# Sign convention of the row-maximum parts in both attention layers: the constant rows of the key stack, and the GpSimd and VectorE sequences that split the maximum into three bf16 parts

A Trainium2 kernel in raw Bass, reviewed for correctness before it was run.

## The reference

~~~python
import numpy as np
import jax
import jax.numpy as jnp
def _softmax(x, axis=-1):
    return jax.nn.softmax(x, axis=axis)
def _gelu(x):
    return jax.nn.gelu(x, approximate=True)
def _silu(x):
    return jax.nn.silu(x)
def _sigmoid(x):
    return jax.nn.sigmoid(x)
def _layernorm(x, axis=-1, eps=1e-05):
    m = jnp.mean(x, axis=axis, keepdims=True)
    v = jnp.var(x, axis=axis, keepdims=True)
    return (x - m) / jnp.sqrt(v + eps)
def _scatter_add(tgt, idx, src, axis=0):
    return tgt.at[idx].add(src)
def _segment_sum(src, seg, n):
    return jax.ops.segment_sum(src, seg, n)
kernel_name = 'mk_recurrent_d2_jaxref_r8_bce96d'
def setup_inputs(seed: int=0):
    np.random.seed(seed)
    _w = jnp.asarray
    def _L0_attn_setup():
        import jax, jax.numpy as jnp
        import numpy as np
        D_MODEL = 128
        N_HEADS = 16
        D_HEAD = D_MODEL // N_HEADS
        RPE_HIDDEN = 32
        def _rpe_bias(T, w1, b1, w2, b2):
            pos = jnp.arange(T, dtype=jnp.float32)
            rel = pos[:, None] - pos[None, :]
            rel = jnp.sign(rel) * jnp.log1p(jnp.abs(rel))
            h = jax.nn.relu(rel[..., None] * w1[0] + b1)
            bias = h @ w2 + b2
            return jnp.transpose(bias, (2, 0, 1))
        key = jax.random.key(seed)
        ks = jax.random.split(key, 8)
        B, T = (2, 256)
        s = lambda fan_in: 1.0 / np.sqrt(fan_in)
        return {'x': jax.random.normal(ks[0], (B, T, D_MODEL), dtype=jnp.float32), 'w_qkv': jax.random.uniform(ks[1], (D_MODEL, 3 * D_MODEL), jnp.float32, -s(D_MODEL), s(D_MODEL)), 'b_qkv': jnp.zeros((3 * D_MODEL,), jnp.float32), 'w_out': jax.random.uniform(ks[2], (D_MODEL, D_MODEL), jnp.float32, -s(D_MODEL), s(D_MODEL)), 'b_out': jnp.zeros((D_MODEL,), jnp.float32), 'w1_rpe': jax.random.uniform(ks[3], (1, RPE_HIDDEN), jnp.float32, -1.0, 1.0), 'b1_rpe': jax.random.uniform(ks[4], (RPE_HIDDEN,), jnp.float32, -1.0, 1.0), 'w2_rpe': jax.random.uniform(ks[5], (RPE_HIDDEN, N_HEADS), jnp.float32, -s(RPE_HIDDEN), s(RPE_HIDDEN)), 'b2_rpe': jnp.zeros((N_HEADS,), jnp.float32)}
    _L0_attn_in = _L0_attn_setup()
    def _L0_ffn_setup():
        import jax, jax.numpy as jnp
        import numpy as np
        ALPHA = 1.702
        LIMIT = 7.0
        TOP_K = 2
        key = jax.random.key(seed)
        ks = jax.random.split(key, 4)
        B, S, H, E, I = (2, 128, 128, 8, 256)
        return {'hidden_states': jax.random.normal(ks[0], (B, S, H), jnp.float32), 'router_weight': jax.random.normal(ks[1], (E, H), jnp.float32), 'router_bias': jnp.zeros((E,), jnp.float32), 'gate_up_proj': jax.random.normal(ks[2], (E, H, 2 * I), jnp.float32) * 0.02, 'gate_up_bias': jnp.zeros((E, 2 * I), jnp.float32), 'down_proj': jax.random.normal(ks[3], (E, I, H), jnp.float32) * 0.02, 'down_bias': jnp.zeros((E, H), jnp.float32)}
    _L0_ffn_in = _L0_ffn_setup()
    def _L1_attn_setup():
        import jax, jax.numpy as jnp
        import numpy as np
        B, S, D, H = (2, 256, 128, 16)
        HD = D // H
        key = jax.random.key(seed)
        ks = jax.random.split(key, 5)
        x = jax.random.normal(ks[0], (B, S, D), dtype=jnp.float32)
        qk_w = jax.random.normal(ks[1], (D, 2 * D), dtype=jnp.float32) * 0.02
        qk_b = jnp.zeros((2 * D,), dtype=jnp.float32)
        v_w = jax.random.normal(ks[2], (D, D), dtype=jnp.float32) * 0.02
        cproj_w = jax.random.normal(ks[3], (D, D), dtype=jnp.float32) * 0.02
        resid_gain = jnp.ones((1, H, 1, 1), dtype=jnp.float32)
        skip_gain = jnp.ones((1, H, 1, 1), dtype=jnp.float32)
        centre_gain = jnp.ones((1, H, 1, 1), dtype=jnp.float32)
        return {'x': x, 'qk_w': qk_w, 'qk_b': qk_b, 'v_w': v_w, 'cproj_w': cproj_w, 'resid_gain': resid_gain, 'skip_gain': skip_gain, 'centre_gain': centre_gain}
    _L1_attn_in = _L1_attn_setup()
    def _L1_ffn_setup():
        import jax, jax.numpy as jnp
        import numpy as np
        key = jax.random.key(seed)
        k1, k2, k3, k4, k5 = jax.random.split(key, 5)
        d_in, d_out, r = (128, 128, 32)
        x = jax.random.normal(k1, (8, 1024, d_in), dtype=jnp.float32)
        W = jax.random.normal(k2, (d_out, d_in), dtype=jnp.float32) * (1.0 / np.sqrt(d_in))
        b = jax.random.normal(k3, (d_out,), dtype=jnp.float32) * 0.01
        V_r = jax.random.normal(k4, (d_in, r), dtype=jnp.float32) * (1.0 / np.sqrt(d_in))
        C = jax.random.normal(k5, (d_out, r), dtype=jnp.float32) * (1.0 / np.sqrt(r))
        return {'x': x, 'W': W, 'b': b, 'V_r': V_r, 'C': C}
    _L1_ffn_in = _L1_ffn_setup()
    _d = {'L0_attn_x': _L0_attn_in['x'], 'L0_attn_w_qkv': _L0_attn_in['w_qkv'], 'L0_attn_b_qkv': _L0_attn_in['b_qkv'], 'L0_attn_w_out': _L0_attn_in['w_out'], 'L0_attn_b_out': _L0_attn_in['b_out'], 'L0_attn_w1_rpe': _L0_attn_in['w1_rpe'], 'L0_attn_b1_rpe': _L0_attn_in['b1_rpe'], 'L0_attn_w2_rpe': _L0_attn_in['w2_rpe'], 'L0_attn_b2_rpe': _L0_attn_in['b2_rpe'], 'L0_ffn_router_weight': _L0_ffn_in['router_weight'], 'L0_ffn_router_bias': _L0_ffn_in['router_bias'], 'L0_ffn_gate_up_proj': _L0_ffn_in['gate_up_proj'], 'L0_ffn_gate_up_bias': _L0_ffn_in['gate_up_bias'], 'L0_ffn_down_proj': _L0_ffn_in['down_proj'], 'L0_ffn_down_bias': _L0_ffn_in['down_bias'], 'L1_attn_qk_w': _L1_attn_in['qk_w'], 'L1_attn_qk_b': _L1_attn_in['qk_b'], 'L1_attn_v_w': _L1_attn_in['v_w'], 'L1_attn_cproj_w': _L1_attn_in['cproj_w'], 'L1_attn_resid_gain': _L1_attn_in['resid_gain'], 'L1_attn_skip_gain': _L1_attn_in['skip_gain'], 'L1_attn_centre_gain': _L1_attn_in['centre_gain'], 'L1_ffn_W': _L1_ffn_in['W'], 'L1_ffn_b': _L1_ffn_in['b'], 'L1_ffn_V_r': _L1_ffn_in['V_r'], 'L1_ffn_C': _L1_ffn_in['C']}
    _x0 = _d['L0_attn_x']
    _d['L0_attn_x'] = jax.random.normal(jax.random.fold_in(jax.random.key(seed), 1), (16, 256, 128), dtype=_x0.dtype)
    del _x0
    return _d
def reference(L0_attn_x, L0_attn_w_qkv, L0_attn_b_qkv, L0_attn_w_out, L0_attn_b_out, L0_attn_w1_rpe, L0_attn_b1_rpe, L0_attn_w2_rpe, L0_attn_b2_rpe, L0_ffn_router_weight, L0_ffn_router_bias, L0_ffn_gate_up_proj, L0_ffn_gate_up_bias, L0_ffn_down_proj, L0_ffn_down_bias, L1_attn_qk_w, L1_attn_qk_b, L1_attn_v_w, L1_attn_cproj_w, L1_attn_resid_gain, L1_attn_skip_gain, L1_attn_centre_gain, L1_ffn_W, L1_ffn_b, L1_ffn_V_r, L1_ffn_C):
    def _L0_attn_ref(x, w_qkv, b_qkv, w_out, b_out, w1_rpe, b1_rpe, w2_rpe, b2_rpe):
        import jax, jax.numpy as jnp
        import numpy as np
        D_MODEL = 128
        N_HEADS = 16
        D_HEAD = D_MODEL // N_HEADS
        RPE_HIDDEN = 32
        def _rpe_bias(T, w1, b1, w2, b2):
            pos = jnp.arange(T, dtype=jnp.float32)
            rel = pos[:, None] - pos[None, :]
            rel = jnp.sign(rel) * jnp.log1p(jnp.abs(rel))
            h = jax.nn.relu(rel[..., None] * w1[0] + b1)
            bias = h @ w2 + b2
            return jnp.transpose(bias, (2, 0, 1))
        B, T, C = x.shape
        qkv = x @ w_qkv + b_qkv
        q, k, v = jnp.split(qkv, 3, axis=-1)
        def heads(t):
            return jnp.transpose(t.reshape(B, T, N_HEADS, D_HEAD), (0, 2, 1, 3))
        q, k, v = (heads(q), heads(k), heads(v))
        scores = jnp.einsum('bhtd,bhsd->bhts', q, k) / np.sqrt(D_HEAD)
        scores = scores + _rpe_bias(T, w1_rpe, b1_rpe, w2_rpe, b2_rpe)[None]
        attn = jax.nn.softmax(scores, axis=-1)
        out = jnp.einsum('bhts,bhsd->bhtd', attn, v)
        out = jnp.transpose(out, (0, 2, 1, 3)).reshape(B, T, C)
        return out @ w_out + b_out
    def _L0_ffn_ref(hidden_states, router_weight, router_bias, gate_up_proj, gate_up_bias, down_proj, down_bias):
        import jax, jax.numpy as jnp
        import numpy as np
        ALPHA = 1.702
        LIMIT = 7.0
        TOP_K = 2
        B, S, H = hidden_states.shape
        E, _, two_I = gate_up_proj.shape
        I = two_I // 2
        flat = hidden_states.reshape(B * S, H)
        logits = flat @ router_weight.T + router_bias
        scores = jax.nn.softmax(logits, axis=-1)
        topk_w, topk_idx = jax.lax.top_k(scores, TOP_K)
        gu = jnp.einsum('th,ehn->ten', flat, gate_up_proj) + gate_up_bias
        gate = jnp.minimum(gu[..., :I], LIMIT)
        up = jnp.clip(gu[..., I:], -LIMIT, LIMIT)
        glu = gate * jax.nn.sigmoid(gate * ALPHA)
        act = (up + 1.0) * glu
        down = jnp.einsum('tei,eih->teh', act, down_proj) + down_bias
        gathered = jnp.take_along_axis(down, topk_idx[:, :, None], axis=1)
        out = (gathered * topk_w[:, :, None]).sum(axis=1)
        return out.reshape(B, S, H)
    def _L1_attn_ref(x, qk_w, qk_b, v_w, cproj_w, resid_gain, skip_gain, centre_gain):
        import jax, jax.numpy as jnp
        import numpy as np
        B, S, D, H = (2, 256, 128, 16)
        HD = D // H
        b, s, d = x.shape
        h, hd = (H, d // H)
        qk = x @ qk_w + qk_b
        q, k = jnp.split(qk, 2, axis=-1)
        v = x @ v_w
        q = q.reshape(b, s, h, hd).transpose(0, 2, 1, 3)
        k = k.reshape(b, s, h, hd).transpose(0, 2, 1, 3)
        v = v.reshape(b, s, h, hd).transpose(0, 2, 1, 3)
        scores = jnp.einsum('bhqd,bhkd->bhqk', q, k) / jnp.sqrt(jnp.float32(hd))
        causal = jnp.tril(jnp.ones((s, s), dtype=bool))
        neg = jnp.finfo(scores.dtype).min
        scores = jnp.where(causal, scores, neg)
        attn = jax.nn.softmax(scores, axis=-1)
        row = jnp.arange(1, s + 1, dtype=jnp.float32)
        uniform = jnp.tril(jnp.ones((s, s), dtype=jnp.float32) / row[:, None])
        eye = jnp.eye(s, dtype=jnp.float32)
        new_attn = resid_gain * attn + skip_gain * eye[None, None] - centre_gain * uniform[None, None]
        out = jnp.einsum('bhqk,bhkd->bhqd', new_attn, v)
        out = out.transpose(0, 2, 1, 3).reshape(b, s, d)
        out = out @ cproj_w
        return out
    def _L1_ffn_ref(x, W, b, V_r, C):
        import jax, jax.numpy as jnp
        import numpy as np
        base = jnp.einsum('bsd,od->bso', x, W) + b
        correction = jnp.einsum('bsr,or->bso', jnp.einsum('bsd,dr->bsr', x, V_r), C)
        return base + correction
    x = L0_attn_x
    xn = _layernorm(x, axis=-1)
    s = _L0_attn_ref(xn, L0_attn_w_qkv, L0_attn_b_qkv, L0_attn_w_out, L0_attn_b_out, L0_attn_w1_rpe, L0_attn_b1_rpe, L0_attn_w2_rpe, L0_attn_b2_rpe)
    g = _silu(_L0_ffn_ref(xn, L0_ffn_router_weight, L0_ffn_router_bias, L0_ffn_gate_up_proj, L0_ffn_gate_up_bias, L0_ffn_down_proj, L0_ffn_down_bias))
    x = x + s * g
    xn = _layernorm(x, axis=-1)
    s = _L1_attn_ref(xn, L1_attn_qk_w, L1_attn_qk_b, L1_attn_v_w, L1_attn_cproj_w, L1_attn_resid_gain, L1_attn_skip_gain, L1_attn_centre_gain)
    g = _silu(_L1_ffn_ref(xn, L1_ffn_W, L1_ffn_b, L1_ffn_V_r, L1_ffn_C))
    x = x + s * g
    return x
_drawn_inputs = setup_inputs
def setup_inputs(seed=0):
    import zlib
    import numpy as np
    out = dict(_drawn_inputs(seed))
    spreads = {'L0_attn_b_qkv': (0.0, 0.8),
     'L0_attn_b_out': (0.0, 0.8),
     'L0_attn_b2_rpe': (0.0, 2.0),
     'L0_ffn_router_bias': (0.0, 0.8),
     'L0_ffn_gate_up_bias': (0.0, 0.8),
     'L0_ffn_down_bias': (0.0, 0.8),
     'L1_attn_qk_b': (0.0, 2.0),
     'L1_attn_resid_gain': (1.0, 0.6),
     'L1_attn_skip_gain': (1.0, 0.6),
     'L1_attn_centre_gain': (1.0, 0.6)}
    factors = {'L0_attn_w_qkv': 8.0,
     'L0_attn_w_out': 8.0,
     'L0_attn_w1_rpe': 8.0,
     'L0_attn_b1_rpe': 8.0,
     'L0_attn_w2_rpe': 8.0,
     'L0_ffn_router_weight': 8.0,
     'L0_ffn_gate_up_proj': 8.0,
     'L0_ffn_down_proj': 8.0,
     'L1_attn_qk_w': 64.0,
     'L1_ffn_b': 200.0,
     'L1_attn_v_w': 8.0,
     'L1_attn_cproj_w': 8.0,
     'L1_ffn_W': 8.0,
     'L1_ffn_V_r': 8.0,
     'L1_ffn_C': 8.0}
    for name, (base, spread) in spreads.items():
        noise = np.random.default_rng([zlib.crc32(name.encode()), seed]).standard_normal(out[name].shape)
        drawn = base * np.exp(spread * noise) if base else spread * noise
        out[name] = jnp.asarray(drawn.astype(out[name].dtype))
    for name, factor in factors.items():
        out[name] = (out[name] * factor).astype(out[name].dtype)
    return out
~~~

## The kernel before

This version passed the check below.

Parts that the change does not touch are left out, as marked.

~~~python
from contextlib import ExitStack
import concourse.bass as bass
from concourse import mybir
ALU = mybir.AluOpType
ACT = mybir.ActivationFunctionType
F32 = mybir.dt.float32
BF16 = mybir.dt.bfloat16
U32 = mybir.dt.uint32
I32 = mybir.dt.int32
AX = mybir.AxisListType
P = 128
B, T, D = 16, 256, 128
H, HD = 16, 8
Q4 = 4
NT = B * T // P
E, I = 8, 256
TOPK = 2
G = 8
SLOT_TILES = NT * TOPK + E
BIASES = 5 * E + 1
FLIGHT = 8
SPARE = FLIGHT * P
RPE = 32
RANK = 32
ALPHA, LIMIT = 1.702, 7.0
EPS = 1e-5
QSCALE = float(HD) ** -0.5
NEG = -1.0e30
PARTS = 3
PAIRS = 6
PART_ROWS = ((slice(0, 3), slice(3, 5), slice(5, 6)), (slice(1, 6, 2), slice(0, 5, 4), slice(2, 3)))
PART_DMAS = 6
QROWS = PAIRS * HD
MROW = 96
REL = 512
TAB = 384
C_EYE, C_MA, C_MB = 0, P, 2 * P
C_UT = 3 * P
C_RANK = C_UT + T + P
C_FLIP = C_RANK + E
C_BEFORE = C_FLIP + 128
C_TILES = C_BEFORE + 128
C_ROWS = C_TILES + NT + SLOT_TILES
C_SPARE = C_ROWS + NT
C_ALL = C_SPARE + FLIGHT
W_LOADS, R_LOADS = 14, 5
PAIR_OF_ONES = float.fromhex("0x1.007f00p+0")
class Step:
    def __init__(self, k, J=0, period=3, count=B):
        self.k, self.J, self.period, self.count = k, J, period, count
    def n(self, d=0):
        return self.k + d + self.period * self.J
    def turn(self, d=0):
        return (self.k + d) // self.period + self.J
    def has(self, d=0):
        return 0 <= self.k + d < self.count
    def buf(self, d=0):
        return (self.k + d) % self.period
class Shared:
    pass
def build(nc, x_in, w_qkv, b_qkv, w_out, b_out, w1_rpe, b1_rpe, w2_rpe, b2_rpe, router_w, router_b,
          gu_w, gu_b, down_w, down_b, qk_w, qk_b, v_w, cproj_w, resid, skip, centre, f_w, f_b, f_v, f_c,
          consts, rel, out):
    with ExitStack() as ctx:
        def sb(name, shape, dt=F32):
            return ctx.enter_context(nc.sbuf_tensor(name, shape, dt))
        def sem(name):
            return ctx.enter_context(nc.semaphore(name))
        v = Shared()
        v.sem = sem
        v.x_in, v.w_qkv, v.b_qkv, v.w_out, v.b_out, v.w1_rpe = x_in, w_qkv, b_qkv, w_out, b_out, w1_rpe
# ... lines 72 to 75 left out
        v.ps = ctx.enter_context(nc.psum_tensor("ps", [P, 8, 512], F32))
# ... lines 77 to 81 left out
        v.qs = sb("qs", [P, 3, H, T], BF16)
        v.ks = sb("ks", [P, 3, H, T], BF16)
        v.tabB = sb("tabB", [P, H, TAB])
        v.tabA = sb("tabA", [P, H, TAB], BF16)
        v.vpad = sb("vpad", [P, 3, 8, 160])
        v.onespad = sb("onespad", [P, 4, 32])
        v.cst = sb("cst", [P, C_ALL])
        v.eyeb = sb("eyeb", [P, P], BF16)
# ... lines 90 to 114 left out
        v.mx = sb("mx", [P, 3, 2, H])
        v.mres = sb("mres", [P, H, 2])
        v.m3 = sb("m3", [P, PARTS, H, 2], BF16)
        v.mT = sb("mT", [PARTS * 2 * H, P], BF16)
        v.rden = sb("rden", [P, T])
# ... lines 120 to 125 left out
        v.wgu = v.qs[:, 1:3].rearrange("p b h t -> p (b h t)").bitcast(F32).rearrange("p (e n) -> p e n", e=E)
        v.wdn = v.ks[:, 1].rearrange("p h t -> p (h t)").bitcast(F32).rearrange("p (e c n) -> p e c n", e=E, c=2)
        v.biases = v.tabA[:].rearrange("p h u -> p (h u)")[:, 0:BIASES * P]
        v.w_load, v.b_zero, v.b_load = sem("ex_weights"), sem("ex_bias_zero"), sem("ex_biases")
        v.squares = v.probs[:, 6:8, :].rearrange("p a b -> p (a b)").rearrange("p (t d) -> p t d", d=D)
        v.scratch = v.probs[:, 0:6, :].rearrange("p a b -> p (a b)")
        v.bias_f = nc.dram_tensor("bias_f", (H, REL), F32, kind="Internal")
        v.bias_r = nc.dram_tensor("bias_r", (H, REL), BF16, kind="Internal")
        v.parts_d = nc.dram_tensor("parts_d", (3, 2, PAIRS, P, T), BF16, kind="Internal")
        v.bias3_d = nc.dram_tensor("bias3_d", (PARTS, BIASES, P), BF16, kind="Internal")
        v.slots_in = nc.dram_tensor("slots_in", (SLOT_TILES * P, D + 2), F32, kind="Internal")
        v.mixed = nc.dram_tensor("mixed", (SPARE + TOPK * B * T, D), F32, kind="Internal")
# ... lines 138 to 142 left out
def setup(nc, v):
# ... lines 144 to 169 left out
    NB = H * TAB // 512
# ... lines 171 to 183 left out
    small_cp = sem("su_small_cp")
    zeroed = sem("su_zeroed")
    ln, sq, rs = sem("su_ln"), sem("su_sq"), sem("su_rs")
    tr, trc, lg = sem("su_tr"), sem("su_trc"), sem("su_lg")
# ... lines 188 to 192 left out
    with nc.Block() as block:
        def small_weights(dve):
            dve.wait_ge(small_mm, 1)
            nc.vector.tensor_scalar(v.cols[:, 0:1], ps[:, 2, 0:1], QSCALE, None, ALU.mult).then_inc(small_cp, 1)
            nc.vector.tensor_copy(v.cols[:, 1:3], ps[:, 2, 1:3]).then_inc(small_cp, 1)
            nc.vector.tensor_scalar(v.cols[:, 3:4], ps[:, 2, 3:4], QSCALE, None, ALU.mult).then_inc(small_cp, 1)
            nc.vector.tensor_copy(v.cols[:, 4:6], ps[:, 2, 4:6]).then_inc(small_cp, 1)
            nc.vector.tensor_copy(fvT, ps[0:RANK, 2, 128:256]).then_inc(small_cp, 1)
# ... lines 201 to 207 left out
        def routing(dve, meanwhile):
# ... lines 209 to 226 left out
            step(nc.vector.tensor_tensor(L, ps[:, 7, 0:NT * E].rearrange("p (t e) -> p t e", e=E),
                                         v.rb[:].unsqueeze(1).broadcast_to([P, NT, E]), ALU.add))
            pick(L, m1, one1)
            step(nc.vector.scalar_tensor_tensor(L2, one1, -3.0e38, L, ALU.mult, ALU.add))
            pick(L2, m2, one2)
            nc.vector.tensor_tensor(both, one1, one2, ALU.add).then_inc(chosen, 1)
            nc.vector.tensor_tensor(ew, L, wide(m1), ALU.subtract).then_inc(chosen, 1)
            nc.vector.tensor_tensor(gap, m2, m1, ALU.subtract).then_inc(chosen, 1)
            meanwhile(dve)
            dve.wait_ge(counted, 1)
            run = L2
            for e in range(E):
                step(nc.vector.tensor_tensor_scan(run[:, :, e], ones128[:, 0:NT], ps[:, 1, e:NT * E:E], 0.0, ALU.mult, ALU.add))
            step(nc.vector.tensor_copy(cnt, run[:, NT - 1, :]))
            more = cand.rearrange("p t e -> p (t e)").rearrange("p (e t) -> p e t", e=E)
            step(nc.vector.tensor_tensor(more, cnt.unsqueeze(2).broadcast_to([P, E, NT]),
                                         cst[:, C_TILES:C_TILES + NT].unsqueeze(1).broadcast_to([P, E, NT]), ALU.is_gt))
            step(nc.vector.tensor_reduce(tiles, more, AX.X, ALU.add))
            step(nc.vector.tensor_tensor_scan(ends, ones128[:, 0:E], tiles, 0.0, ALU.mult, ALU.add))
            step(nc.vector.tensor_tensor(tiles, ends, tiles, ALU.subtract))
            step(nc.vector.tensor_tensor(run, run, ps[:, 1, 0:NT * E].rearrange("p (t e) -> p t e", e=E), ALU.subtract))
            step(nc.vector.tensor_tensor(run, run, ps[:, 0, 0:NT * E].rearrange("p (t e) -> p t e", e=E), ALU.add))
            step(nc.vector.scalar_tensor_tensor(run, tiles.unsqueeze(1).broadcast_to([P, NT, E]), float(P), run,
                                                ALU.mult, ALU.add))
            for k, hot in enumerate((one1, one2)):
                step(nc.vector.tensor_tensor(cand, hot, run, ALU.mult))
                step(nc.vector.tensor_reduce(m1, cand, AX.X, ALU.add))
                step(nc.vector.tensor_copy(v.place[:, k, :], m1))
                step(nc.vector.tensor_scalar(v.rowid[:, k, :], cst[:, C_ROWS:C_SPARE], float(k * B * T), None, ALU.add))
            own = one1.rearrange("p t e -> p (t e)")[0:1, 0:SLOT_TILES]
            step(nc.vector.tensor_scalar(own, cst[0:1, C_TILES + NT:C_ROWS], ends[0:1, 0:1], None, ALU.is_ge))
            for e in range(1, E - 1):
                step(nc.vector.scalar_tensor_tensor(own, cst[0:1, C_TILES + NT:C_ROWS], ends[0:1, e:e + 1], own,
                                                    ALU.is_ge, ALU.add))
            step(nc.vector.tensor_copy(v.owner[:], own))
            dve.wait_ge(ex, 2)
            step(nc.vector.tensor_reduce(m2, ew, AX.X, ALU.add))
            step(nc.vector.reciprocal(v.wt[:, 0, :], m2))
            step(nc.vector.tensor_tensor(v.wt[:, 1, :], v.wt[:, 0, :], gap, ALU.mult))
        @block.sync
        def _(sp):
# ... lines 268 to 305 left out
            sp.dma_start(v.bias_r[:, :], brv).then_inc(bias_st, 16)
            sp.dma_start(v.bias_f[:, :], bfw).then_inc(bias_st, 16)
            sp.wait_ge(bias_st, 32)
            for i, src in enumerate((v.bias_r, v.bias_f)):
                sp.dma_start((v.tabA, v.tabB)[i][:], bass.AP(src, 1, [[1, P], [REL, H], [1, TAB]])).then_inc(tab_ld[i], 16)
            sp.wait_ge(eb_parts, 6)
            sp.dma_start(v.bias3_d[:].rearrange("c r n -> r c n"), b3[:]).then_inc(eb_load, 16)
            sp.wait_ge(eb_load, 64)
            sp.dma_start(v.slots_in[:, :].rearrange("(t p) d -> p t d", p=P),
                         zero.unsqueeze(1).broadcast_to([P, SLOT_TILES, D + 2])).then_inc(eb_load, 16)
            sp.wait_ge(c_load, 16 * 3)
            sp.dma_start(v.share, v.consts[0, C_UT:C_UT + T].partition_broadcast(P)).then_inc(eb_load, 16)
            sp.wait_ge(eb_load, 96)
        @block.gpsimd
        def _(pool):
            for buf in range(3):
                nc.gpsimd.memset(v.qs[:, buf].bitcast(F32), 0.0).then_inc(zeroed, 1)
                nc.gpsimd.memset(v.ks[:, buf].bitcast(F32), 0.0).then_inc(zeroed, 1)
            nc.gpsimd.memset(v.vpad[:], 0.0).then_inc(zeroed, 1)
            nc.gpsimd.memset(v.onespad[:], 0.0).then_inc(zeroed, 1)
            pool.wait_ge(zeroed, 8)
            for i in range(4):
                nc.gpsimd.memset(v.onespad[:, i, 8 * i:8 * i + 8], 1.0).then_inc(zeroed, 1)
            pool.wait_ge(zeroed, 12)
            nc.gpsimd.memset(v.ks[MROW:P].rearrange("p b h t -> p (b h t)").bitcast(F32), PAIR_OF_ONES).then_inc(zeroed, 1)
        @block.vector
        def _(dve):
            nc.vector.memset(v.eps[:], EPS).then_inc(ln, 1)
            nc.vector.memset(zero, 0.0).then_inc(eb_parts, 1)
            nc.vector.memset(v.ones[:], 1.0).then_inc(copied, 1)
            nc.vector.memset(v.onesb[:], 1.0).then_inc(copied, 1)
            nc.vector.memset(v.onesT[:], 1.0).then_inc(copied, 1)
            nc.vector.memset(hid[RPE:RPE + 1, :], 1.0).then_inc(copied, 1)
            layernorm_vector(nc, dve, v, ln, sq, rs, x_load, 0)
            dve.wait_ge(r_load, 16 * R_LOADS)
            nc.vector.tensor_scalar(hid[0:RPE, :], relb, rpc[:, 0:1], rpc[:, 1:2], ALU.mult, ALU.add).then_inc(hidden, 1)
            dve.wait_ge(hidden, 1)
            nc.vector.tensor_scalar(hid[0:RPE, :], hid[0:RPE, :], 0.0, None, ALU.max).then_inc(hidden, 1)
            for i in range(4):
                nc.vector.tensor_copy(w2p[:, 4 * i:4 * i + 4], w2[:, i:H:4]).then_inc(hidden, 1)
            dve.wait_ge(c_load, 16 * 3)
            nc.vector.tensor_copy(v.eyeb[:], eye).then_inc(copied, 1)
            nc.vector.tensor_copy(v.maskA[:], cst[:, C_MA:C_MA + P]).then_inc(copied, 1)
            nc.vector.tensor_copy(v.maskB[:], cst[:, C_MB:C_MB + P]).then_inc(copied, 1)
            nc.vector.tensor_copy(flipb, flip).then_inc(copied, 1)
            dve.wait_ge(bias_mm, 2)
            nc.vector.tensor_copy(brv, ps[0:H, 1, :]).then_inc(bias_cp, 1)
            nc.vector.tensor_copy(bfw, ps[0:H, 0, :]).then_inc(bias_cp, 1)
            layernorm_vector(nc, dve, v, ln, sq, rs, x_load, 1)
# ... lines 355 to 374 left out
            for c in range(PARTS):
                nc.vector.tensor_copy(b3[:, c, :], braw[:]).then_inc(eb_parts, 1)
                if c < PARTS - 1:
                    dve.wait_ge(eb_parts, 2 * c + 2)
                    nc.vector.tensor_tensor(braw[:], braw[:], b3[:, c, :], ALU.subtract).then_inc(eb_parts, 1)
                    dve.wait_ge(eb_parts, 2 * c + 3)
            routing(dve, small_weights)
# ... lines 382 to 456 left out
def layernorm_vector(nc, dve, v, ln, sq, rs, x_load, half):
# ... lines 458 to 461 left out
    dve.wait_ge(x_load[half], 16)
    nc.vector.tensor_reduce(s, xh, AX.X, ALU.add).then_inc(ln, 1)
    dve.wait_ge(ln, n + 1)
    nc.vector.tensor_scalar(m, s, 1.0 / D, None, ALU.mult).then_inc(ln, 1)
    dve.wait_ge(ln, n + 2)
    nc.vector.tensor_tensor(gh, xh, m.unsqueeze(2).broadcast_to([P, 16, D]), ALU.subtract).then_inc(ln, 1)
    dve.wait_ge(sq, half + 1)
    nc.vector.tensor_reduce(var, v.squares, AX.X, ALU.add).then_inc(ln, 1)
    dve.wait_ge(rs, half + 1)
    nc.vector.reciprocal(r, r).then_inc(ln, 1)
# ... lines 472 to 488 left out
def experts(nc, v):
# ... lines 490 to 516 left out
    with nc.Block() as block:
# ... lines 518 to 598 left out
        def _(dve):
            def body(s):
                if s.has():
                    b = s.buf() % 2
                    dve.wait_ge(gu_full, s.n() + 1)
                    if s.has(-2):
                        dve.wait_ge(glu, s.n(-2) + 1)
                        dve.wait_ge(a_done, s.n(-2) + 1)
                    nc.vector.tensor_scalar(gt[:, b, :], ps[:, b, 0:I], LIMIT, None, ALU.min).then_inc(clipped, 1)
                    nc.vector.tensor_scalar(up[:, b, :], ps[:, b, I:2 * I], LIMIT, -LIMIT, ALU.min, ALU.max
                                            ).then_inc(clipped, 1)
                if s.has(-1):
# ... lines 611 to 613 left out
                    if s.has(-3):
                        dve.wait_ge(a_full, s.n(-3) + 1)
                    nc.vector.scalar_tensor_tensor(ac[:, b, :], up[:, b, :], 1.0, gl[:, b, :], ALU.add, ALU.mult
                                                   ).then_inc(a_done, 1)
                if s.has(-3):
# ... lines 619 to 622 left out
                    nc.vector.tensor_tensor(rows[:, b:b + 1], xg[:, b, D:D + 1], cst[:, C_SPARE + b:C_SPARE + b + 1], ALU.max
                                            ).then_inc(y_evac, 1)
                    nc.vector.tensor_scalar(yo[:, b % 4, :], ps[:, 6 + b % 2, 0:D], xg[:, b, D + 1:D + 2], None, ALU.mult
                                            ).then_inc(y_evac, 1)
            run(dve, body)
        @block.gpsimd
        def _(pool):
            def body(s):
                if s.has(-4):
                    pool.wait_ge(y_evac, 2 * (s.n(-4) + 1))
                if s.has():
                    b = s.buf() % 2
                    pool.wait_ge(sig, s.n() + 1)
                    if s.has(-2):
                        pool.wait_ge(a_done, s.n(-2) + 1)
                    nc.gpsimd.tensor_tensor(gl[:, b, :], gt[:, b, :], sg[:, b, :], ALU.mult).then_inc(glu, 1)
                if s.has(-4):
                    b = s.buf(-4)
                    nc.gpsimd.indirect_dma_start(v.mixed[:, :], bass.IndirectOffsetOnAxis(ap=rows[:, b:b + 1], axis=0),
                                                 yo[:, b % 4, :], None).then_inc(y_store[b % 4], 16)
            run(pool, body)
            for b in range(4):
                pool.wait_ge(y_store[b], 16 * (SLOT_TILES // 4))
def middle(nc, v):
# ... lines 647 to 655 left out
    got = [sem(f"mi_loaded{i}") for i in range(4)]
    cleared = sem("mi_stacks_cleared")
    mix, s1 = sem("mi_mix"), sem("mi_sigmoid")
    scaled = sem("mi_scaled")
    res, nrm = sem("mi_residual"), sem("mi_normalise")
    sqt, fin = sem("mi_sqrt"), sem("mi_scale_and_shift")
    RES = 10
# ... lines 663 to 667 left out
    with nc.Block() as block:
        @block.sync
        def _(sp):
            for g in range(G):
                if g >= 4:
                    sp.wait_ge(res, RES * (g - 4) + 2)
                for k in range(TOPK):
                    first = SPARE + B * T * k + 4 * P * g
                    sp.dma_start(four(ys[:, g % 4, k]),
                                 v.mixed[first:first + 4 * P, :].rearrange("(c p) d -> p c d", p=P)).then_inc(got[g % 4], 16)
        @block.gpsimd
        def _(pool):
            for g in range(G + 1):
                if g in (5, 6):
                    nc.gpsimd.memset(v.qs[:, g - 4].bitcast(F32), 0.0).then_inc(cleared, 1)
                if g == 7:
                    nc.gpsimd.memset(v.ks[:, 1].bitcast(F32), 0.0).then_inc(cleared, 1)
                if g < G:
                    y, z = ys[:, g % 4, 0], ys[:, g % 4, 1]
                    pool.wait_ge(got[g % 4], 32 * (g // 4 + 1))
                    nc.gpsimd.tensor_tensor(y, y, z, ALU.add).then_inc(mix, 1)
                if g >= 1:
                    y, z = ys[:, (g - 1) % 4, 0], ys[:, (g - 1) % 4, 1]
                    pool.wait_ge(s1, g)
                    nc.gpsimd.tensor_tensor(z, y, sgm[:, (g - 1) % 2], ALU.mult).then_inc(scaled, 1)
            pool.wait_ge(cleared, 3)
            pool.wait_ge(scaled, G)
            nc.gpsimd.memset(v.ks[MROW:P, 1].bitcast(F32), PAIR_OF_ONES).then_inc(cleared, 1)
        @block.vector
        def _(dve):
            def residual(g):
                n = RES * g
                z = four(ys[:, g % 4, 1])
                dve.wait_ge(scaled, g + 1)
                nc.vector.tensor_tensor(z, z, tiles(gate, g), ALU.mult).then_inc(res, 1)
                dve.wait_ge(res, n + 1)
                nc.vector.tensor_tensor(tiles(x, g), tiles(x, g), z, ALU.add).then_inc(res, 1)
            def moments(g):
                n = RES * g + 2
                dve.wait_ge(res, n)
                for c in range(4):
                    nc.vector.bn_stats(bst[:, g % 2, c, :], x[:, 4 * g + c, :]).then_inc(res, 1)
                dve.wait_ge(res, n + 4)
                if g >= 4:
                    dve.wait_ge(sqt, g // 2 - 1)
                for c in range(4):
                    nc.vector.bn_aggr(mv[:, g // 2 % 2, 4 * (g % 2) + c, :], bst[:, g % 2, c, :]).then_inc(res, 1)
            def scale_and_shift(k):
                r, m = stat[:, 2, 8 * k:8 * k + 8], stat[:, 3, 8 * k:8 * k + 8]
                dve.wait_ge(sqt, k + 1)
                nc.vector.reciprocal(r, r).then_inc(fin, 1)
                dve.wait_ge(fin, 2 * k + 1)
# ... lines 720 to 796 left out
class Units:
# ... lines 798 to 813 left out
    def before(self, k, pos):
        n = len(self.order) * k + pos - 3
        while n >= 0:
# ... lines 817 to 820 left out
            n -= 3
        return None
def attention(nc, v, layer):
    U = Units(8 if layer == 0 else 6, layer == 0)
    NU = U.count
    ps, x, gate, xnT, probs, qs, ks = v.ps, v.x, v.gate, v.xnT, v.probs, v.qs, v.ks
    cst, vpad, onespad, cols, xb, cum = v.cst, v.vpad, v.onespad, v.cols, v.xb, v.cum
    qkf, qkr, qk3, mx, mres, m3, mT = v.qkf, v.qkr, v.qk3, v.mx, v.mres, v.m3, v.mT
    rden, on, yt, eyeb, maskA, maskB = v.rden, v.on, v.yt, v.eyeb, v.maskA, v.maskB
    wqk, wo = (v.wqk0, v.wo0) if layer == 0 else (v.wqk1, v.wo1)
# ... lines 831 to 833 left out
    misc = ps[:, 7, :]
    def sem(name):
        return v.sem(f"l{layer}_{name}")
    full = {"A": sem("a_full"), "B": sem("b_full")}
    used = {"A": sem("a_used"), "B": sem("b_used")}
    exp_done = sem("exp_done") if layer == 0 else used["B"]
    pv_done = sem("pv_done")
    if layer:
        added = sem("added")
        sum_done = sem("sum_done")
    qk_full, v_full = sem("qk_full"), sem("v_full")
    y_full, mt_full = sem("y_full"), sem("mt_full")
    qk_evac, v_evac = sem("qk_evac"), sem("v_evac")
    y_evac, mt_evac = sem("y_evac"), sem("mt_evac")
    s1_done, r1_done, s2_done, s3_done = sem("s1"), sem("r1"), sem("s2"), sem("s3")
    xb_done = sem("xb")
    max_parts = sem("max_parts")
    rd_done, on_done = sem("rd"), sem("on")
    part_st = [sem(f"part_st{i}") for i in range(3)]
    stack_ld = [sem(f"stack_ld{i}") for i in range(3)]
    max_ld = [sem(f"max_ld{i}") for i in range(3)]
    if layer == 0:
        sorted_in = sem("sorted_in")
        labelled = sem("labelled")
        rest_done = sem("rest_done")
    else:
        e_full, e_evac, shaped = sem("e_full"), sem("e_evac"), sem("shaped")
        fin_done = sem("fin")
        out_st = [sem(f"out_st{i}") for i in range(3)]
    STACK_DMAS = 2
    PROJECT = 10 if layer else 14
    GROUPS = 4
    LOOP = 3
    MISC = ["QK", "V", "E", "Y", "M"] if layer else ["QK", "V", "Y", "M"]
    LAG = {"QK": 1, "V": 0, "E": -2, "Y": -2, "M": 0}
    EVAC = {"QK": qk_evac, "V": v_evac, "Y": y_evac, "M": mt_evac}
    if layer:
        EVAC["E"] = e_evac
    COUNT = {"QK": 2, "V": 2, "E": 2, "Y": 1, "M": 1}
    def misc_free(eng, s, use):
        at = MISC.index(use)
        for back in range(0, -3, -1):
            for m in reversed(MISC[:at] if back == 0 else MISC):
                if s.has(back + LAG[m]):
                    eng.wait_ge(EVAC[m], COUNT[m] * (s.n(back + LAG[m]) + 1))
                    return
    def heads_of(kind, j):
        if layer == 0:
            return range(4 * (j // 2), 4 * (j // 2) + 4), j % 2, T
# ... lines 883 to 885 left out
    def emit(eng, body):
        pipeline(eng, body, -1, LOOP, 4, B + 1, 3, B)
    with nc.Block() as block:
        @block.sync
        def _(sp):
            def ahead(*counts):
                return [c if isinstance(c, int) else sp.snap(sp.to_reg(c)) for c in counts]
            def stacks(s):
# ... lines 894 to 904 left out
                if s.has(-2):
                    sp.wait_ge(full["B"], scored)
                for a, stack in ((0, qs), (1, ks)):
                    sp.dma_start(stack[0:QROWS, b].rearrange("r h t -> r (h t)"),
                                 v.parts_d[b, a].rearrange("r (d h) t -> (r d) (h t)", d=HD)).then_inc(stack_ld[b], 16)
            def maxima(s):
                b = s.buf()
                (turned,) = ahead(s.n() + 1)
                sp.wait_ge(mt_evac, turned)
                sp.dma_start(qs[MROW:MROW + PARTS, b].rearrange("c h (u p) -> c (h u) p", p=P), mT[:]
                             ).then_inc(max_ld[b], 16)
            def body(s):
# ... lines 917 to 923 left out
                sp.dma_start(v.wgu, v.gu_w.rearrange("e h n -> h e n")).then_inc(v.w_load, 16)
                sp.dma_start(v.wdn, v.down_w.rearrange("e (c i) h -> i e c h", c=2)).then_inc(v.w_load, 16)
                sp.wait_ge(v.b_zero, 1)
                sp.dma_start(v.biases[0:PARTS, :], v.bias3_d[:].rearrange("c r n -> c (r n)")).then_inc(v.b_load, 16)
                sp.wait_ge(v.w_load, 32)
                sp.wait_ge(v.b_load, 16)
            for b in range(3):
                uses = len(range(b, B, 3))
                sp.wait_ge(max_ld[b], 16 * uses)
                if layer:
                    sp.wait_ge(out_st[b], 16 * uses)
        def rest_one(eng, ops, s):
            eng.wait_ge(s1_done, s.n(1) + 1)
            ops.tensor_tensor(qkr[:], qkf[:], qk3[:, :, 0, :], ALU.subtract).then_inc(r1_done, 1)
        def rest_two(eng, ops, s):
            eng.wait_ge(s2_done, s.n(1) + 1)
            ops.tensor_tensor(qk3[:, :, 2, :], qkr[:], qk3[:, :, 1, :], ALU.subtract).then_inc(s3_done, 1)
        def add_tiles(pool, s, g):
            pool.wait_ge(pv_done, NU * s.n(-2) + 4 + g // 2 + 1)
            later = probs[:, g, :].rearrange("p (h t) -> p h t", t=T)[:, :, P:T]
            second = probs[:, 4 + g // 2, :].rearrange("p (h t) -> p h t", t=P)[:, 4 * (g % 2):4 * (g % 2) + 4, :]
            nc.gpsimd.tensor_tensor(later, later, second, ALU.add).then_inc(added, 1)
        def parts_gpsimd(pool, s):
            m = mx[:, s.buf()].rearrange("p t h -> p h t")
            n = 4 * s.n()
            pool.wait_ge(used["A"], NU * (s.n() + 1))
            pool.wait_ge(mt_full, s.n(-1) + 1)
            nc.gpsimd.tensor_scalar(m3[:, 0], m, -1.0, None, ALU.mult).then_inc(max_parts, 1)
            pool.wait_ge(max_parts, n + 1)
            nc.gpsimd.tensor_tensor(mres[:], m, m3[:, 0], ALU.add).then_inc(max_parts, 1)
            pool.wait_ge(max_parts, n + 2)
            nc.gpsimd.tensor_scalar(m3[:, 1], mres[:], -1.0, None, ALU.mult).then_inc(max_parts, 1)
            pool.wait_ge(max_parts, n + 3)
            nc.gpsimd.tensor_tensor(mres[:], mres[:], m3[:, 1], ALU.add).then_inc(rest_done, 1)
            pool.wait_ge(rest_done, s.n() - (LOOP - 1))
            nc.gpsimd.tensor_scalar(m3[:, 2], mres[:], -1.0, None, ALU.mult).then_inc(max_parts, 1)
        @block.gpsimd
        def _(pool):
            if layer == 0:
                for k in range(TOPK):
                    if k:
                        pool.wait_ge(sorted_in, 16 * NT)
                    nc.gpsimd.tensor_copy(v.rows[:, :, D:D + 1], v.rowid[:, k].unsqueeze(2)).then_inc(labelled, 1)
                    nc.gpsimd.tensor_copy(v.rows[:, :, D + 1:D + 2], v.wt[:, k].unsqueeze(2)).then_inc(labelled, 1)
                    pool.wait_ge(labelled, 2 * (k + 1))
                    for t in range(NT):
                        nc.gpsimd.indirect_dma_start(v.slots_in[:, :],
                                                     bass.IndirectOffsetOnAxis(ap=v.place[:, k, t:t + 1], axis=0),
                                                     v.rows[:, t, :], None).then_inc(sorted_in, 16)
                pool.wait_ge(sorted_in, 16 * TOPK * NT)
            def body(s):
                if layer and s.has(-2):
                    for g in range(GROUPS):
                        add_tiles(pool, s, g)
                if s.has(1) and (layer or s.k >= LOOP):
                    rest_one(pool, nc.gpsimd, s)
                    rest_two(pool, nc.gpsimd, s)
                if layer == 0 and s.has() and s.k >= LOOP:
                    parts_gpsimd(pool, s)
            emit(pool, body)
        @block.vector
        def _(dve):
# ... lines 986 to 991 left out
            def add_bias(s, j, lag, slot):
# ... lines 993 to 997 left out
                nc.vector.tensor_tensor(probs[:, j, :].rearrange("p (h n) -> p h n", n=T),
                                        ring[:, slot].rearrange("p (h n) -> p h n", n=T),
                                        v.tabB[:, heads[0]:heads[0] + 4, off:off + T], ALU.add).then_inc(used["B"], 1)
            def divide(s):
                if layer == 0:
# ... lines 1003 to 1006 left out
                dve.wait_ge(rd_done, s.n(-2) + 1)
                if s.has(-3):
                    dve.wait_ge(y_full, s.n(-3) + 1)
                if layer == 0:
                    nc.vector.tensor_tensor(on[:], od[:, 0:T], rden[:], ALU.mult).then_inc(on_done, 1)
                else:
                    nc.vector.scalar_tensor_tensor(on[:], od[:, 0:T], cols[:, 5:6], rden[:], ALU.mult, ALU.mult
                                                   ).then_inc(on_done, 1)
            def add_shape(s):
                dve.wait_ge(e_full, s.n(-2) + 1)
                dve.wait_ge(on_done, s.n(-2) + 1)
                n = 2 * s.n(-2)
                nc.vector.tensor_tensor_scan(cum[:], v.onesT[:], misc[:, T:2 * T], 0.0, ALU.mult, ALU.add).then_inc(e_evac, 1)
                nc.vector.tensor_tensor(on[:], misc[:, 0:T], on[:], ALU.add).then_inc(e_evac, 1)
                dve.wait_ge(e_evac, n + 2)
                nc.vector.tensor_tensor(cum[:], cum[:], v.share, ALU.mult).then_inc(shaped, 1)
                dve.wait_ge(shaped, n + 1)
                nc.vector.tensor_tensor(on[:], on[:], cum[:], ALU.add).then_inc(shaped, 1)
            def maximum_parts(s):
                m = mx[:, s.buf()].rearrange("p t h -> p h t")
                n = 4 * s.n()
                dve.wait_ge(used["A"], NU * (s.n() + 1))
                if s.has(-1):
                    dve.wait_ge(mt_full, s.n(-1) + 1)
                nc.vector.tensor_scalar(m3[:, 0], m, -1.0, None, ALU.mult).then_inc(max_parts, 1)
                dve.wait_ge(max_parts, n + 1)
                nc.vector.scalar_tensor_tensor(mres[:], m, -1.0, m3[:, 0], ALU.mult, ALU.subtract).then_inc(max_parts, 1)
                dve.wait_ge(max_parts, n + 2)
                nc.vector.tensor_copy(m3[:, 1], mres[:]).then_inc(max_parts, 1)
                dve.wait_ge(max_parts, n + 3)
                nc.vector.tensor_tensor(m3[:, 2], mres[:], m3[:, 1], ALU.subtract).then_inc(max_parts, 1)
            def project(s):
                y = yt[:].rearrange("p (c d) -> p c d", c=2)
                o = misc[:, 0:T].rearrange("p (c d) -> p c d", c=2)
                dve.wait_ge(y_full, s.n(-2) + 1)
                g = gate[:, bass.ds(s.n(-2) * 2, 2), :]
                if layer == 0:
                    if s.k == 2:
                        dve.wait_ge(sorted_in, 16 * TOPK * NT)
                    nc.vector.tensor_tensor(g, o, v.bo[:].unsqueeze(1).broadcast_to([P, 2, D]), ALU.add).then_inc(y_evac, 1)
                else:
                    xt = x[:, bass.ds(s.n(-2) * 2, 2), :]
                    if s.has(-3):
                        dve.wait_ge(out_st[s.buf(-3)], 16 * (s.turn(-3) + 1))
                    nc.vector.tensor_tensor(y, o, g, ALU.mult).then_inc(y_evac, 1)
                    dve.wait_ge(y_evac, s.n(-2) + 1)
                    nc.vector.tensor_tensor(y, xt, y, ALU.add).then_inc(fin_done, 1)
            def body(s):
                if layer == 0 and s.k == 0:
                    rest_one(dve, nc.vector, s)
                    rest_two(dve, nc.vector, s)
                for pos, (kind, j, lag) in enumerate(U.order):
                    if layer == 0 and pos == 10 and s.has(-2):
                        divide(s)
                    if U.exists(s.k, lag):
                        if kind == "A":
                            maximum(s, j, U.slot(s.k, pos))
                        elif layer == 0:
                            add_bias(s, j, lag, U.slot(s.k, pos))
                    if kind == "A" and j == NU - 1 and s.has() and (layer or s.k < LOOP):
                        maximum_parts(s)
                    if layer and pos == 4 and s.has(-2):
# ... lines 1069 to 1071 left out
                    if layer == 0 and s.has(1):
                        if pos == 1 and s.k < LOOP and s.k != 0:
                            rest_one(dve, nc.vector, s)
                        if pos == 4 and s.k < LOOP and s.k != 0:
                            rest_two(dve, nc.vector, s)
                    if pos == PROJECT and s.has(-2):
# ... lines 1078 to 1152 left out
        def _(pe):
# ... lines 1154 to 1160 left out
            def first_pass(s, pos, j):
# ... lines 1162 to 1166 left out
                for n, h in enumerate(heads):
                    last = n == len(heads) - 1
                    q = qs[0:MROW, b, h, P * t:P * t + P]
                    at = o[:, w * n:w * n + w]
                    if layer == 0:
                        if n % 2 == 0:
                            off = P * (1 - t)
                            nc.tensor.matmul(o[:, T * n:T * n + 2 * T], eyeb[:], v.tabA[:, h:h + 2, off:off + T],
                                             start=True, stop=False, skip_group_check=True)
                        mm = nc.tensor.matmul(at, q, ks[0:MROW, b, h, :], start=False, stop=True, skip_group_check=True)
                    elif w == T:
                        if n % 2 == 0:
                            diagonal = o[:, T * n:T * n + 2 * T].rearrange("p (h t) -> p h t", t=T)[:, :, P:T]
                            nc.tensor.matmul(diagonal, eyeb[:], maskA[:].unsqueeze(1).broadcast_to([P, 2, P]),
                                             start=True, stop=False, skip_group_check=True)
                        mm = nc.tensor.matmul(at, q, ks[0:MROW, b, h, :], start=False, stop=True, skip_group_check=True)
                    else:
                        if n % 4 == 0:
# ... lines 1185 to 1241 left out
            def body(s):
# ... lines 1243 to 1289 left out
                if s.has():
                    misc_free(pe, s, "M")
                    pe.wait_ge(max_parts, 4 * (s.n() + 1))
                    nc.tensor.transpose(misc[0:PARTS * 2 * H, 0:P // 2].bitcast(BF16),
                                        m3[:].rearrange("p c h t -> p (c h t)"), eyeb[:]).then_inc(mt_full, 1)
            emit(pe, body)
_INS = ['L0_attn_x', 'L0_attn_w_qkv', 'L0_attn_b_qkv', 'L0_attn_w_out', 'L0_attn_b_out', 'L0_attn_w1_rpe',
# ... lines 1297 to 1322 left out
def kernel(**inputs):
# ... lines 1324 to 1331 left out
    for name, a in given.items():
        a = _np.ascontiguousarray(a)
        arrays[f"in_{name}_dram"] = a
        args.append(nc.dram_tensor(f"in_{name}_dram", a.shape, _mybir.dt.from_np(a.dtype), kind="ExternalInput").ap())
    shape = inputs["L0_attn_x"].shape
    args.append(nc.dram_tensor("out_0_dram", shape, _mybir.dt.float32, kind="ExternalOutput").ap())
# ... lines 1338 to 1341 left out
~~~

## The change

The second score pass subtracts each row's maximum inside the matmul, through three bf16 part rows in `qs` set against constant rows in `ks`. The change stores the parts with positive sign and moves the minus into the constant rows of `ks`, so each part is a plain rounding or a subtraction. GpSimd then needs four instructions instead of five and no longer uses the semaphore `rest_done`. It rounds to bf16 by adding a slice of zeros from `onespad`, while VectorE uses `tensor_copy` and `tensor_tensor`.

~~~diff
--- before.py
+++ after.py
@@ -43,9 +43,9 @@
 C_ROWS = C_TILES + NT + SLOT_TILES
 C_SPARE = C_ROWS + NT
 C_ALL = C_SPARE + FLIGHT
 W_LOADS, R_LOADS = 14, 5
-PAIR_OF_ONES = float.fromhex("0x1.007f00p+0")
+PAIR_OF_MINUS_ONES = float.fromhex("-0x1.007f00p+0")
 class Step:
     def __init__(self, k, J=0, period=3, count=B):
         self.k, self.J, self.period, self.count = k, J, period, count
     def n(self, d=0):
@@ -326,9 +326,9 @@
             pool.wait_ge(zeroed, 8)
             for i in range(4):
                 nc.gpsimd.memset(v.onespad[:, i, 8 * i:8 * i + 8], 1.0).then_inc(zeroed, 1)
             pool.wait_ge(zeroed, 12)
-            nc.gpsimd.memset(v.ks[MROW:P].rearrange("p b h t -> p (b h t)").bitcast(F32), PAIR_OF_ONES).then_inc(zeroed, 1)
+            nc.gpsimd.memset(v.ks[MROW:P].rearrange("p b h t -> p (b h t)").bitcast(F32), PAIR_OF_MINUS_ONES).then_inc(zeroed, 1)
         @block.vector
         def _(dve):
             nc.vector.memset(v.eps[:], EPS).then_inc(ln, 1)
             nc.vector.memset(zero, 0.0).then_inc(eb_parts, 1)
@@ -691,9 +691,9 @@
                     pool.wait_ge(s1, g)
                     nc.gpsimd.tensor_tensor(z, y, sgm[:, (g - 1) % 2], ALU.mult).then_inc(scaled, 1)
             pool.wait_ge(cleared, 3)
             pool.wait_ge(scaled, G)
-            nc.gpsimd.memset(v.ks[MROW:P, 1].bitcast(F32), PAIR_OF_ONES).then_inc(cleared, 1)
+            nc.gpsimd.memset(v.ks[MROW:P, 1].bitcast(F32), PAIR_OF_MINUS_ONES).then_inc(cleared, 1)
         @block.vector
         def _(dve):
             def residual(g):
                 n = RES * g
@@ -854,9 +854,8 @@
     max_ld = [sem(f"max_ld{i}") for i in range(3)]
     if layer == 0:
         sorted_in = sem("sorted_in")
         labelled = sem("labelled")
-        rest_done = sem("rest_done")
     else:
         e_full, e_evac, shaped = sem("e_full"), sem("e_evac"), sem("shaped")
         fin_done = sem("fin")
         out_st = [sem(f"out_st{i}") for i in range(3)]
@@ -944,20 +943,19 @@
             second = probs[:, 4 + g // 2, :].rearrange("p (h t) -> p h t", t=P)[:, 4 * (g % 2):4 * (g % 2) + 4, :]
             nc.gpsimd.tensor_tensor(later, later, second, ALU.add).then_inc(added, 1)
         def parts_gpsimd(pool, s):
             m = mx[:, s.buf()].rearrange("p t h -> p h t")
+            nothing = onespad[:].rearrange("p a b -> p (a b)")[:, 8:8 + 2 * H].rearrange("p (h t) -> p h t", t=2)
             n = 4 * s.n()
             pool.wait_ge(used["A"], NU * (s.n() + 1))
             pool.wait_ge(mt_full, s.n(-1) + 1)
-            nc.gpsimd.tensor_scalar(m3[:, 0], m, -1.0, None, ALU.mult).then_inc(max_parts, 1)
+            nc.gpsimd.tensor_tensor(m3[:, 0], m, nothing, ALU.add).then_inc(max_parts, 1)
             pool.wait_ge(max_parts, n + 1)
-            nc.gpsimd.tensor_tensor(mres[:], m, m3[:, 0], ALU.add).then_inc(max_parts, 1)
+            nc.gpsimd.tensor_tensor(mres[:], m, m3[:, 0], ALU.subtract).then_inc(max_parts, 1)
             pool.wait_ge(max_parts, n + 2)
-            nc.gpsimd.tensor_scalar(m3[:, 1], mres[:], -1.0, None, ALU.mult).then_inc(max_parts, 1)
+            nc.gpsimd.tensor_tensor(m3[:, 1], mres[:], nothing, ALU.add).then_inc(max_parts, 1)
             pool.wait_ge(max_parts, n + 3)
-            nc.gpsimd.tensor_tensor(mres[:], mres[:], m3[:, 1], ALU.add).then_inc(rest_done, 1)
-            pool.wait_ge(rest_done, s.n() - (LOOP - 1))
-            nc.gpsimd.tensor_scalar(m3[:, 2], mres[:], -1.0, None, ALU.mult).then_inc(max_parts, 1)
+            nc.gpsimd.tensor_tensor(m3[:, 2], mres[:], m3[:, 1], ALU.subtract).then_inc(max_parts, 1)
         @block.gpsimd
         def _(pool):
             if layer == 0:
                 for k in range(TOPK):
@@ -1027,11 +1025,11 @@
                 n = 4 * s.n()
                 dve.wait_ge(used["A"], NU * (s.n() + 1))
                 if s.has(-1):
                     dve.wait_ge(mt_full, s.n(-1) + 1)
-                nc.vector.tensor_scalar(m3[:, 0], m, -1.0, None, ALU.mult).then_inc(max_parts, 1)
+                nc.vector.tensor_copy(m3[:, 0], m).then_inc(max_parts, 1)
                 dve.wait_ge(max_parts, n + 1)
-                nc.vector.scalar_tensor_tensor(mres[:], m, -1.0, m3[:, 0], ALU.mult, ALU.subtract).then_inc(max_parts, 1)
+                nc.vector.tensor_tensor(mres[:], m, m3[:, 0], ALU.subtract).then_inc(max_parts, 1)
                 dve.wait_ge(max_parts, n + 2)
                 nc.vector.tensor_copy(m3[:, 1], mres[:]).then_inc(max_parts, 1)
                 dve.wait_ge(max_parts, n + 3)
                 nc.vector.tensor_tensor(m3[:, 2], mres[:], m3[:, 1], ALU.subtract).then_inc(max_parts, 1)
~~~

## The check

The check is the build for the chip, then a run in the instruction-level simulator with its race detector on. The run must end, and the outputs must be finite and agree with the reference within bounds. The ways it can end:

A. it passes
B. a data race: two accesses to the same memory (SBUF, PSUM or DRAM) that nothing orders, a PSUM bank conflict among them
C. a semaphore race: a wait that different increments can meet, or an increment or clear that is not ordered with a wait and can change what the wait sees
D. deadlock or hang: instructions wait on each other for ever, whether the build finds the cycle, the simulator stops, or the run times out
E. NaN or inf turns up in an output or on the way
F. wrong values: finite, but they differ from the reference by more than the check allows
G. a read of memory that was never written or still holds another tile's data, or an access out of bounds
H. the build refuses the kernel: no space, an operand or instruction that the hardware rules do not allow, or a check of the builder such as low-precision accumulation
I. the chip stops the program with an error

## The review, before the run

**Constant rows of `ks`.** This is the riskiest place. `ks` is BF16, but `nc.gpsimd.memset(v.ks[MROW:P]....bitcast(F32), PAIR_OF_MINUS_ONES)` writes it as fp32 words, so one word must hold two bf16 values.

The old constant `0x1.007f00p+0` has fraction 0x007f00/2^24, which is the 23-bit mantissa 0x003F80. Its word is 0x3F803F80, and both halves are 0x3F80 = +1.0.

The new constant is `-0x1.007f00p+0`. Negating an fp32 flips bit 31 only, so the word is 0xBF803F80. The high half is 0xBF80 = -1.0, but the low half is still 0x3F80 = +1.0. Two bf16 minus ones are 0xBF80BF80, mantissa 0x00BF80, which would be written `-0x1.017f00p+0`.

The innermost axis of `ks` is the key position t, of even length 256. Rows 96 to 127 therefore hold +1 at one parity of t (even t with the low half first) and -1 at the other. The memset in `middle` repeats this for buffer 1.

**Effect on the scores.** The parts now sum to +m. At half of the keys the second pass computes s - m as intended, and at the other half s + m. The first pass stops at row 96 (`ks[0:MROW, ...]`), so m itself is still right.

Size in layer 0: `w_qkv` is uniform within ±1/sqrt(128), times 8, on normalised x, so q and k have a spread near 8/sqrt(3) = 4.6. Scores after `QSCALE` spread near 4.6² = 21, before the position bias, which is also scaled up. A row maximum over 256 keys is around 60.

A wrong-sign key close to the maximum gives exp(about 120). fp32 overflows above about 88.7, so `probs` holds inf in many rows. The visible code has no clamp between the scores and the exponential.

The denominator becomes inf and its reciprocal 0. The zeros of `vpad` and `onespad` times inf also give NaN in the matmul. Layer 1 has larger scores still (`qk_w` × 64). A finite wrong result would need every wrong-sign key to have s + m below 88.7, which these spreads rule out.

**`nothing`.** Flattened `onespad` has ones at 0–7, 40–47, 80–87 and 120–127. The slice 8:40 is 32 zeros, shaped [P, 16, 2] like `m`. It is written in `setup`, before the attention block. Safe.

**`max_parts` counts.** GpSimd now makes four increments per step, with waits at n+1, n+2 and n+3 and n = 4·s.n(). VectorE makes the same four for `s.k < LOOP`. TensorE waits for `4 * (s.n() + 1)`. No increment is missing, and the visible code has no remaining use of `rest_done`.

**Reuse of `mres` and `m3`.** The fourth GpSimd instruction reads both after n+3. The next step starts behind `mt_full`, which follows TensorE's wait on all four increments. `mx` is still read behind `used["A"]`. Safe.

**Arithmetic of the split.** m0 = bf16(m), r = m - m0, m1 = bf16(r), m2 = bf16(r - m1). The operand order of both subtractions is right, and positive parts do match constant rows of -1. The intended sign change is consistent; only the bit pattern breaks it.

**Instruction rules.** GpSimd touches SBUF only. The VectorE inputs all start at partition 0. Mixed fp32 and bf16 inputs were already used before. No new shape or out-of-range access appears.

**Initialisation.** Rows 48–95 of the stacks stay zero, and `qs` rows 99–127 are not loaded by `maxima`. The order of the memsets is unchanged: `zeroed` at 12 in `setup`, and `cleared` at 3 in `middle`.

Least trust: `PAIR_OF_MINUS_ONES = float.fromhex("-0x1.007f00p+0")`.

A 2%, B 1%, C 1%, D 1%, E 86%, F 7%, G 1%, H 1%, I 0%.

Forecast: E

## The result

The version produced NaN or inf.

~~~text
NonfiniteError: dt.float32@probs_set:[[8192, 128], [1, 1024]]_acted has 56198 nonfinite elements, 42.87567138671875%
~~~

## The repair

A later version passed the same check. Against the failing version:

~~~diff
--- before.py
+++ after.py
@@ -38,19 +38,19 @@
 C_UT = 3 * P
 C_RANK = C_UT + T + P
 C_FLIP = C_RANK + E
 C_BEFORE = C_FLIP + 128
 C_TILES = C_BEFORE + 128
 C_ROWS = C_TILES + NT + SLOT_TILES
 C_SPARE = C_ROWS + NT
 C_ALL = C_SPARE + FLIGHT
 W_LOADS, R_LOADS = 14, 5
-PAIR_OF_MINUS_ONES = float.fromhex("-0x1.007f00p+0")
+PAIR_OF_MINUS_ONES = float.fromhex("-0x1.017f00p+0")
 class Step:
     def __init__(self, k, J=0, period=3, count=B):
         self.k, self.J, self.period, self.count = k, J, period, count
     def n(self, d=0):
         return self.k + d + self.period * self.J
     def turn(self, d=0):
         return (self.k + d) // self.period + self.J
     def has(self, d=0):
         return 0 <= self.k + d < self.count
~~~

## Why

The fault is one constant, used by two memsets.

`PAIR_OF_MINUS_ONES = float.fromhex("-0x1.007f00p+0")` is written into the BF16 key stack `ks` through `.bitcast(F32)`, so each fp32 word must hold two bf16 values.

- The old value `0x1.007f00p+0` has the 24-bit fraction 0x007f00, which is the 23-bit mantissa 0x003F80. Its word is 0x3F803F80: +1.0 and +1.0.
- The minus sign sets only bit 31. The word becomes 0xBF803F80: the high half is -1.0 and the low half is still +1.0.
- Two bf16 minus ones are the word 0xBF80BF80.

The memset of `v.ks[MROW:P]` in `setup` therefore fills rows 96 to 127 with +1 and -1 alternating along the key position. The other half of the change stores the parts of the row maximum m with positive sign, so the constant rows are the only place where the minus can come from. With the parts in `qs[MROW:MROW + PARTS, b]`, half of the keys get s - m and the other half get s + m. The first pass is not affected, because it reads `ks[0:MROW, b, h, :]`, so m itself is right.

The message fits this. The pattern `[[8192, 128], [1, 1024]]` covers 131072 elements, and 56198 of them are 42.88%. Keys with the right sign have s - m at or near zero at most, so their exponentials cannot overflow. Keys with the wrong sign are at most half of the tile, 65536. If all the nonfinite elements lie among them, about 86% of that half overflowed, which needs s + m above about 88.7.

The repair changes one line, the constant to `-0x1.017f00p+0`. The fraction 0x017f00 is the mantissa 0x00BF80, and the word is 0xBF80BF80. Both memsets, the one in `setup` and the one for buffer 1 in `middle`, take the value from this name, so both are put right. This cures the fault: each key now subtracts m, and the version passed the same check, its comparison of values included.

The rest of the change stands unaltered in the passing version: the zeros slice `nothing`, the subtractions on GpSimd and VectorE, four increments of `max_parts`, and no `rest_done`. None of it caused the failure.

Some points stay open. The matmul of the second pass and the exponential are in lines left out. That the `_acted` in the tool's name means the exponential's output is an inference from the name and the sizes. The message does not say which layer or step it met; the `setup` memset already spoils layer 0, which comes first. Which parity of key has the wrong sign depends on the order of the halves in a word, and the result is the same in kind either way.

## On a chip

Yes: the same bits would be written on a chip, so half of the keys would enter the softmax with the maximum added instead of subtracted. This rests on the code and the arithmetic of the constant. Whether the exponential there would give inf or a saturated value for such large finite scores is not shown, but the attention weights would be wrong either way.

## The review in hindsight

The review was right in both cause and letter. The step that decided it was to write the constant out as a word: "so the word is 0xBF803F80. The high half is 0xBF80 = -1.0, but the low half is still 0x3F80 = +1.0." It also gave the value that the repair later used, `-0x1.017f00p+0`, and it followed the wrong sign to an overflow in `probs` rather than stopping at wrong values.

One estimate was loose. "A row maximum over 256 keys is around 60" leaves out the size of the position bias, which the review mentions but does not work out. With m at 60 and a spread of 21, only wrong-sign keys above about 1.4 spreads would overflow, which is roughly 4% of a tile. The run shows 42.88%, so typical sums were much larger, if the tile belongs to layer 0. The conclusion does not depend on it.

## What to carry to other kernels

When a narrow dtype is filled through a wider bitcast, write the fill value out as a bit pattern and check every half separately. Negating the wide float flips one sign bit, so only one of the packed elements changes sign. When a sign moves from data into a constant, check the constant's bits in every lane it reaches. A maximum that is added instead of subtracted can show up as overflow after the exponential when the scores are large, and a nonfinite share just under one half is a hint to look for a fault in alternate elements.
